# A change to a kernel

A Trainium2 kernel in raw Bass. Each change is traced through the code before it is run; then its result is given, and at the end why.

## The inputs

From the reference program:

~~~python
kernel_name = 'mk_lm_tower_d1_tok_ids1024_r4_69df43'
~~~

The reference program's inputs, by name, type and shape:

~~~text
x: int32 [32, 512]
L0_tok_W: float32 [256, 50257]
L0_attn_Win_f: float32 [1024, 256]
L0_attn_convw_f: float32 [512, 4]
L0_attn_convb_f: float32 [512]
L0_attn_Wx_f: float32 [80, 512]
L0_attn_Wdt_f: float32 [512, 16]
L0_attn_bdt_f: float32 [512]
L0_attn_Alog_f: float32 [512, 32]
L0_attn_Dp_f: float32 [512]
L0_attn_Wout_f: float32 [256, 512]
L0_attn_ln_g_f: float32 [256]
L0_attn_ln_b_f: float32 [256]
L0_attn_Win_b: float32 [1024, 256]
L0_attn_convw_b: float32 [512, 4]
L0_attn_convb_b: float32 [512]
L0_attn_Wx_b: float32 [80, 512]
L0_attn_Wdt_b: float32 [512, 16]
L0_attn_bdt_b: float32 [512]
L0_attn_Alog_b: float32 [512, 32]
L0_attn_Dp_b: float32 [512]
L0_attn_Wout_b: float32 [256, 512]
L0_attn_ln_g_b: float32 [256]
L0_attn_ln_b_b: float32 [256]
L0_attn_Wfuse: float32 [256, 512]
L0_attn_bfuse: float32 [256]
L0_ffn_ln1_weight: float32 [256]
L0_ffn_ln1_bias: float32 [256]
L0_ffn_ln2_weight: float32 [256]
L0_ffn_ln2_bias: float32 [256]
L0_ffn_qkv_weight: float32 [384, 256]
L0_ffn_proj_weight: float32 [256, 256]
L0_ffn_router_weight: float32 [256, 8]
L0_ffn_moe_w1: float32 [8, 256, 512]
L0_ffn_moe_w2: float32 [8, 512, 256]
~~~

## The kernel

This version passes the check below. Parts that the changes do not touch are left out, as marked.

~~~python
import numpy as np
from collections import namedtuple
from contextlib import ExitStack
import concourse.bass as bass
from concourse import mybir
F32 = mybir.dt.float32
F32R = mybir.dt.float32r
BF16 = mybir.dt.bfloat16
I32 = mybir.dt.int32
U32 = mybir.dt.uint32
ALU = mybir.AluOpType
ACT = mybir.ActivationFunctionType
AX_X = mybir.AxisListType.X
P = 128
DM = 256
KD = DM // P
DI = 512
MD = DI // P
NP = MD // 2
NS = 32
RK = 16
NX = 2 * NS + RK
DT_ROWS = (2 * NS, 3 * NS)
NXR = DT_ROWS[1] + RK
TAPS = 4
SEQ = 512
NSEQ = 32
TT = SEQ // P
PAD = TAPS - 1
EPS = 1e-5
DIRS = 2
# ... lines 32 to 35 left out
def mamba_stage(nc, tok_ids, table, w, h1_dram):
    ctx = ExitStack()
    with ctx:
        def sb(name, shape, dt=F32):
            return ctx.enter_context(nc.sbuf_tensor(name, shape, dt))
        def sem(name):
            return ctx.enter_context(nc.semaphore(name))
        win = [[sb(f"win{d}{h}", [P, KD, 2 * DI], F32R) for h in range(2)] for d in range(DIRS)]
        wx = [sb(f"wx{d}", [P, MD, NXR]) for d in range(DIRS)]
        wdt = [sb(f"wdt{d}", [P, DI]) for d in range(DIRS)]
        wdta = [sb(f"wdta{d}", [P, DI]) for d in range(DIRS)]
# ... lines 47 to 61 left out
        ident = sb("ident", [P, P])
        ones = sb("ones", [P, P])
        eps = sb("eps", [P, 1])
# ... lines 65 to 78 left out
        zs = [sb(f"zs{d}", [P, MD, SEQ]) for d in range(DIRS)]
        xd = [sb(f"xd{d}", [P, SEQ]) for d in range(DIRS)]
        bcp = sb("bcp", [NS, SEQ])
        bb = [sb(f"bb{d}", [P, 2, SEQ]) for d in range(DIRS)]
# ... lines 83 to 85 left out
        wk = sb("wk", [P, MD, SEQ])
        yz = sb("yz", [P, MD, SEQ])
        qq = sb("qq", [P, MD, SEQ])
        tp = sb("tp", [P, MD, SEQ])
# ... lines 90 to 95 stand in the diff
        dgt = sb("dgt", [P, MD])
        dct = sb("dct", [P, 1])
        dall = sb("dall", [P, 1])
        live = sb("live", [P, DIRS], I32)
        eh = sq[:, 0, :]
        pj = [ctx.enter_context(nc.psum_tensor(f"pj{i}", [P, SEQ], F32)) for i in range(MD)]
        px = ctx.enter_context(nc.psum_tensor("px", [P, SEQ], F32))
        pss = ctx.enter_context(nc.psum_tensor("pss", [P, SEQ], F32))
        po = [ctx.enter_context(nc.psum_tensor(f"po{i}", [P, SEQ], F32)) for i in range(KD)]
        bc_dram = [nc.dram_tensor(f"bc{d}", [2 * NS, SEQ], F32).ap() for d in range(DIRS)]
# ... lines 106 to 113 stand in the diff
            value = value if isinstance(value, int) else eng.to_reg(value)
            eng.wait_ge(S["c_tab"], 1)
            eng.wait_ge(semaphore, value)
# ... lines 117 to 123 stand in the diff
            k, done = w[d], S[f"ld_w{d}"]
            eng.dma_start(stage(d), k["Win"].rearrange("(k p) e -> p k e", p=P)).then_inc(S[f"ld_win{d}"], 16)
            eng.dma_start(lnb[d][:], k["ln_b"]).then_inc(done, 16)
# ... lines 127 to 129 left out
            for at in DT_ROWS:
                eng.dma_start(wdt[d][at:at + RK, :], k["Wdt"]).then_inc(done, 16)
# ... lines 132 to 137 left out
        def weights_in(eng):
            for d in range(DIRS):
                eng.wait_ge(S[f"ld_w{d}"], 16 * (12 + d))
        @block.sync
        def _(sp):
            sp.dma_start(ids[:], tok_ids).then_inc(S["ld_ids"], 16)
# ... lines 144 to 150 stand in the diff
                sp.dma_start(bb[d][:], bc_dram[d][0:2 * NS:NS, :].partition_broadcast(P)).then_inc(S["bcast"], 16)
            def store_rows(s):
                wait_apart(sp, S["gath"], 16 * TT * (s + 1))
                dst = h1_dram[bass.ds(s * SEQ, SEQ), :].rearrange("(j p) c -> p j c", p=P)
                sp.dma_start(dst, g[:]).then_inc(S["h1_st"], 16)
            def more_states(t, d):
                wait_apart(sp, S["fl_ok"], 3 * t + 3)
                go = sp.value_load(live[0:1, d:d + 1], min_val=0, max_val=1)
                with sp.If(go > 0):
# ... lines 160 to 166 stand in the diff
                            sp.dma_start(bb[1 - d][:, i, :], row.partition_broadcast(P)).then_inc(S["e_bc"], 16)
                        sp.reg_add(sp_count, sp_count, 1)
                    wait_apart(sp, S["e_y"], sp.snap(sp_count) * MD + 1)
                with sp.Else():
                    sp.nop()
# ... lines 172 to 189 left out
        def _(pool):
# ... lines 191 to 205 left out
            def gather(s):
                if not (isinstance(s, int) and s == 0):
                    pool.wait_ge(S["gath"], 16 * TT * s)
                    pool.wait_ge(S["xn_ok"], TT * s)
                    pool.wait_ge(S["h1_st"], 16 * s)
                pool.tensor_copy(idc[:], ids[:, bass.ds(s * TT, TT)]).then_inc(S["idc_ok"], 1)
                wait_apart(pool, S["idc_ok"], s + 1)
                for j in range(TT):
                    pool.indirect_dma_start(out=g[:, j, :], out_offset=None, in_=table,
# ... lines 215 to 221 stand in the diff
                pool.tensor_scalar(nmean[:], mv[:, :, 0], -1.0, 0.0, ALU.mult, ALU.add).then_inc(S["lnv_ok"], 1)
                pool.wait_ge(S["lnv_ok"], 2 * s + 2)
                pool.tensor_tensor(rstd[:], r4[:], neg_half[:], ALU.pow).then_inc(S["lnr_ok"], 1)
                pool.wait_ge(S["lnr_ok"], 2 * s + 1)
                pool.tensor_tensor(shift[:], nmean[:], rstd[:], ALU.mult).then_inc(S["lnr_ok"], 1)
            def row_scale(t):
                pool.wait_ge(S["rv_ok"], t + 1)
                if not (isinstance(t, int) and t == 0):
                    pool.wait_ge(S["fin_ok"], TT * t)
                pool.tensor_tensor(r3[:], r2[:], neg_half[:], ALU.pow).then_inc(S["rr_ok"], 1)
# ... lines 232 to 246 left out
            def scan_inputs(t, d):
                pool.wait_ge(S["dt_ok"], t + 1)
                for m in range(MD):
                    pool.tensor_tensor(wk[:, m, :], v[:, m, :], uc[d][:, m, :], ALU.mult).then_inc(S["dtu_ok"], 1)
                pool.wait_ge(S["bcast"], 16 * (t + 1))
                for m in range(MD):
                    pool.wait_ge(S["dtu_ok"], MD * t + m + 1)
                    if not (isinstance(t, int) and t == 0):
                        pool.wait_ge(S["yz_ok"], NP * (t - 1) + m // 2 + 1)
                    pool.tensor_tensor(tp[:, m, :], wk[:, m, :], bb[d][:, 0, :], ALU.mult).then_inc(S["tp_ok"], 1)
            def add_input(t, d):
                for h in range(NP):
                    mm = slice(2 * h, 2 * h + 2)
                    wait_apart(pool, S["q_ok"], NP * t + h + 1)
                    wait_apart(pool, S["du_ok"], MD * t + 2 * h + 2)
                    pool.wait_ge(S["c_tab"], 1)
# ... lines 263 to 268 stand in the diff
            add_bias(0)
            ln_scale(1)
            scan_inputs(0, 0)
            def slots(s, first):
# ... lines 273 to 288 stand in the diff
                slots(s, False)
            add_rows(2 * NSEQ - 2, 0, NSEQ - 1)
            row_scale(2 * NSEQ - 1)
            add_rows(2 * NSEQ - 1, 1, NSEQ - 1)
            pool.wait_ge(S["acc"], 16 * DIRS * NSEQ)
            pool.wait_ge(S["bias"], 16 * (NSEQ + 1))
            pool.wait_ge(S["gath"], 16 * TT * (NSEQ + 2))
        @block.scalar
        def _(act):
# ... lines 298 to 316 stand in the diff
                    act.wait_ge(S["xt_ps"], KD * s)
                for j in range(TT):
                    act.activation(xn[:, j, :], g[:, j, :], ACT.Identity, bias=shift[:, j:j + 1],
                                   scale=rstd[:, j:j + 1]).then_inc(S["xn_ok"], 1)
            def xt_copy(s):
                for k in range(KD):
                    act.wait_ge(S["xt_ps"], KD * s + k + 1)
                    act.activation(xt[0][:, k, :], pj[k][:], ACT.Copy).then_inc(S["xt_ok"], 1)
            def last_tap_and_bias(t, d, tiles):
                tap = TAPS - 1
                for m in tiles:
# ... lines 328 to 331 left out
                    act.activation(uc[d][:, m, :], pj[m][:], ACT.Identity, bias=convb[d][:, m:m + 1],
                                   scale=convw[d][:, m, tap:tap + 1]).then_inc(S["a_ok"], 1)
# ... lines 334 to 383 left out
            def decays(t, d):
                for m in range(MD):
                    act.wait_ge(S["dt_ok"], t + 1)
                    act.activation(y[:, m, :], v[:, m, :], ACT.Exp, scale=amat[d][:, m, 0:1]).then_inc(S["da_ok"], 1)
            def skip(t, d, tiles):
                for m in tiles:
                    act.wait_ge(S["dtu_ok"], MD * t + m + 1)
                    act.activation(uc[d][:, m, :], uc[d][:, m, :], ACT.Copy, scale=dp[d][:, m:m + 1]
                                   ).then_inc(S["du_ok"], 1)
            def project_copies(t, parts):
                for k in parts:
# ... lines 395 to 401 stand in the diff
                if not (isinstance(t, int) and t < 2):
                    act.wait_ge(S["acc"], 16 * (t - 1))
                for j in range(TT):
                    act.wait_ge(S["f_ps"], 2 * t + j // 2 + 1)
                    act.activation(fb[d][:, j, :], po[j // 2][:, (j % 2) * DM:(j % 2 + 1) * DM], ACT.Copy,
                                   scale=r3[:, j:j + 1]).then_inc(S["fin_ok"], 1)
            def more_states(t, d):
                wait_apart(act, S["fl_ok"], 3 * t + 3)
# ... lines 410 to 439 left out
            def back(t, d, s_next=None):
# ... lines 441 to 459 left out
            back(0, 0, 1)
            def slots(s, first):
                for d in range(DIRS):
                    t = 2 * s + d
                    front(t + 1, 1 - d, not (first and d == 0))
                    more_states(t, d)
                    v_copy(t + 1, 1 - d, range(MD))
                    softplus_abs(t + 1, (0,))
# ... lines 468 to 473 stand in the diff
                    if not (first and d == 0):
                        row_var(t - 1)
                    softplus_log(t + 1, (0,))
                    softplus_sum(t + 1, (1,))
                    softplus_log(t + 1, (1,))
                    if not (first and d == 0):
                        finish(t - 1, 1 - d)
                    back(t + 1, 1 - d, s + 2 if d == 1 else None)
            slots(0, True)
# ... lines 483 to 488 stand in the diff
        def _(pe):
            mm = nc.tensor.matmul
            pe.wait_ge(S["c_tab"], 5)
            def fused_bias():
                weights_in(pe)
                pe.wait_ge(S["rows_ok"], 1)
                for d in range(DIRS):
                    for k in range(KD):
                        mm(po[0][:, 0:DM], fo[:, 0, (d * KD + k) * P:(d * KD + k + 1) * P], wfus[d][:, k, :],
# ... lines 498 to 529 left out
            def dt_proj(t, d):
                pe.wait_ge(S["xd_ok"], t + 1)
                for m in range(MD):
                    pe.wait_ge(S["z_ok"], MD * t + m + 1)
                    rows = slice(DT_ROWS[m % 2], DT_ROWS[m % 2] + RK)
                    mm(pj[m][:], wdt[d][rows, m * P:(m + 1) * P], xd[d][rows, :], start=True, stop=True
                       ).then_inc(S["dt_ps"], 1)
# ... lines 537 to 543 stand in the diff
                pe.wait_ge(S["gt_ok"], 2 * t + 2)
                mm(px[:, 8:8 + MD], ones[:], dgt[:], start=True, stop=True).then_inc(S["cnt_ps"], 1)
            def state_sum(t):
                pe.wait_ge(S["bc_ok"], t + 1)
                if not (isinstance(t, int) and t < 2):
                    pe.wait_ge(S["rv_ok"], t - 1)
                if not (isinstance(t, int) and t == 0):
                    pe.wait_ge(S["q_ok"], NP * t)
                mm(pss[:], smask0[:], bcp[:], start=True, stop=True).then_inc(S["s_ps"], 1)
            def out_proj(t, d, parts):
                for k in parts:
                    if k == 0 and not (isinstance(t, int) and t == 0):
                        pe.wait_ge(S["fin_ok"], TT * t)
                    for m in range(MD):
                        pe.wait_ge(S["yz_ok"], NP * t + m // 2 + 1)
                        i = mm(po[k][:], wout[d][:, m, k * P:(k + 1) * P], yz[:, m, :],
                               start=(m == 0), stop=(m == MD - 1))
                    i.then_inc(S["o_ps"], 1)
            def row_squares(t, last=False):
# ... lines 563 to 575 stand in the diff
                        j = 2 * h + jj
                        for k in range(KD):
                            i = mm(po[h][:, jj * DM:(jj + 1) * DM], fo[:, k, j * P:(j + 1) * P], wfus[d][:, k, :],
                                   start=(k == 0), stop=(k == KD - 1))
                    i.then_inc(S["f_ps"], 1)
            def front(t, d, s_next, turn, back):
# ... lines 582 to 585 left out
                if back > 1:
                    fusion(t - 2, d, (0,))
                dt_proj(t, d)
                if turn:
                    turn_x(s_next)
                if back > 1:
# ... lines 592 to 601 stand in the diff
                if back > 0:
                    out_proj(t - 1, 1 - d, range(1))
                state_sum(t)
                if back > 0:
# ... lines 606 to 613 left out
            def slots(s, first):
                for d in range(DIRS):
                    t = 2 * s + d
                    front(t + 1, 1 - d, s + 1, d == 0, 1 if first and d == 0 else 2)
            slots(0, True)
            with pe.Fori(1, NSEQ) as s:
# ... lines 620 to 625 stand in the diff
            dve.wait_ge(S["c_tab"], 6)
            def split_win(d):
                dve.wait_ge(S[f"ld_win{d}"], 16)
                nc.vector.tensor_copy(win[d][0][:], stage(d)).then_inc(S["split"], 1)
                dve.wait_ge(S["split"], d + 1)
                tt(win[d][1][:], stage(d), win[d][0][:].bitcast(F32), ALU.subtract).then_inc(S["win_ok"], 1)
# ... lines 632 to 642 left out
            def out_weights():
# ... lines 644 to 650 left out
                for d in range(DIRS):
                    for m in range(MD):
                        ts(wout[d][:, m, :], wout[d][:, m, :], wmean[:, d, m:m + 1], None, ALU.subtract)
                    for k in range(KD):
                        ts(wfus[d][:, k, :], wfus[d][:, k, :], lng[d][:, k:k + 1], None, ALU.mult)
                    tt(alb[d][:], almin[d][:], bdt[d][:], ALU.add)
# ... lines 657 to 659 left out
            def ln_stats(s):
                dve.wait_ge(S["gath"], 16 * TT * (s + 1))
                if not (isinstance(s, int) and s == 0):
# ... lines 663 to 670 stand in the diff
            def xt_low(s):
                for k in range(KD):
                    dve.wait_ge(S["xt_ok"], KD * s + k + 1)
                    tt(xt[1][:, k, :], pj[k][:], xt[0][:, k, :].bitcast(F32), ALU.subtract).then_inc(S["xl_ok"], 1)
            def conv(t, d):
                for pair, n in ((0, 0), (0, 1), (0, 2), (1, 0), (1, 1), (1, 2)):
                    tap = TAPS - 2 - n
                    late, early = slice(n + 1, SEQ), slice(0, SEQ - n - 1)
                    to, of = (late, early) if d == 0 else (early, late)
                    for m in (2 * pair, 2 * pair + 1):
# ... lines 681 to 684 left out
                        stt(uc[d][:, m, to], pj[m][:, of], convw[d][:, m, tap:tap + 1], uc[d][:, m, to],
                            ALU.mult, ALU.add).then_inc(S["cv"], 1)
            def bc_product(t, d):
                dve.wait_ge(S["xd_ok"], t + 1)
                if not (isinstance(t, int) and t == 0):
# ... lines 690 to 696 stand in the diff
                if not (isinstance(t, int) and t == 0):
                    dve.wait_ge(S["cnt_ps"], t)
                tt(dgt[:], alb[d][:], px[:, 0:MD], ALU.subtract).then_inc(S["gt_ok"], 1)
                dve.wait_ge(S["gt_ok"], 2 * t + 1)
                stt(dgt[:], dgt[:], DEAD_LOG, alok[d][:], ALU.is_gt, ALU.mult).then_inc(S["gt_ok"], 1)
            def dead_mask(t, d):
                dve.wait_ge(S["cnt_ps"], t + 1)
                nc.vector.tensor_reduce(dct[:], px[:, 8:8 + MD], AX_X, ALU.add).then_inc(S["fl_ok"], 1)
                dve.wait_ge(S["fl_ok"], 3 * t + 1)
                ts(dall[:], dct[:], DI - 0.5, None, ALU.is_gt).then_inc(S["fl_ok"], 1)
                ts(live[0:1, d:d + 1], dct[0:1, :], DI - 0.5, None, ALU.is_le).then_inc(S["fl_ok"], 1)
            def pairs():
# ... lines 709 to 716 stand in the diff
                        ).then_inc(S["g_ok"], 1)
                    dve.wait_ge(S["g_ok"], NP * t + h + 1)
                    tt(wk[:, mm, :], y[:, mm, :], wk[:, mm, :], ALU.subtract).then_inc(S["d0_ok"], 1)
            def softplus_end(t):
                dve.wait_ge(S["d0_ok"], NP * (t + 1))
                stt(v[:], v[:], 0.0, wk[:], ALU.max, ALU.add).then_inc(S["dt_ok"], 1)
            def scan(t, d):
                step = slice(None) if d == 0 else slice(None, None, -1)
                for m in range(MD):
                    dve.wait_ge(S["da_ok"], MD * t + m + 1)
                    dve.wait_ge(S["tp_ok"], MD * t + m + 1)
                    nc.vector.tensor_tensor_scan(tp[:, m, step], y[:, m, step], tp[:, m, step], 0.0, ALU.mult, ALU.add
                                                 ).then_inc(S["h_ok"], 1)
            def dead_part(t, d):
                dve.wait_ge(S["s_ps"], t + 1)
                dve.wait_ge(S["fl_ok"], 3 * t + 2)
                for h, mm in pairs():
                    dve.wait_ge(S["dtu_ok"], MD * t + 2 * h + 2)
                    stt(qq[:, mm, :], over_pair(pss[:]), dall[:], wk[:, mm, :], ALU.mult, ALU.mult
# ... lines 736 to 743 stand in the diff
                step = slice(None) if d == 0 else slice(None, None, -1)
                with dve.If(go > 0):
                    with dve.Fori(1, NS) as n:
                        c = dve.snap(dve_count)
                        if not (isinstance(t, int) and t == 0):
                            dve.wait_ge(S["ss_ps"], t)
                        dve.wait_ge(S["e_bc"], 32 * c + 32)
                        for m in range(MD):
                            at = MD * c + m + 1
# ... lines 753 to 756 left out
                            nc.vector.tensor_tensor_scan(sq[:, 0, step], y[:, m, step], sq[:, 0, step], 0.0, ALU.mult, ALU.add
                                                         ).then_inc(S["e_h"], 1)
                            dve.wait_ge(S["e_h"], at + 1)
                            tt(eh, eh, bb[1 - d][:, 1, :], ALU.mult).then_inc(S["e_hc"], 1)
                            dve.wait_ge(S["e_hc"], at)
                            dve.wait_ge(S[f"mix{m // 2}"], 16 * (t + 1))
                            tt(qq[:, m, :], qq[:, m, :], eh, ALU.add).then_inc(S["e_y"], 1)
                        dve.reg_add(dve_count, dve_count, 1)
                    wait_apart(dve, S["e_y"], dve.snap(dve_count) * MD + 1)
# ... lines 766 to 782 stand in the diff
            dve.nop().then_inc(S["e_y"], 1)
            split_win(0)
            ln_stats(0)
# ... lines 786 to 796 left out
            def slots(s):
                for d in range(DIRS):
# ... lines 799 to 801 left out
                    scan(t, d)
                    if d == 1:
                        ln_stats(s + 2)
# ... lines 805 to 816 stand in the diff
            with dve.Fori(1, NSEQ) as s:
                slots(s)
NCH = 32
BB = 16
NG = 4
NQ = 4
HD = 16
S_A = 32
# ... lines 825 to 829 left out
GD = NG * HD
TOP = 2
PAIR = 512
# ... lines 833 to 835 left out
X_ROWS = NSEQ * SEQ + PAIR
XW = DM + 4
TOKEN, FIRST, AHEAD, SECOND = DM, DM + 1, DM + 2, DM + 3
PICKS = 14
ROUTES = 27
TABLES = 11 + NQ + 2 + 2 * NE + NQ
NTILE = NSEQ * SEQ // P
FF = 512
MF = FF // P
CAP = -(-NSEQ * SEQ * TOP * 5 // (NE * 4))
HALF = 256
# ... lines 847 to 851 left out
def attention_stage(nc, w, h1_dram, out, xd_dram, moe):
    ctx = ExitStack()
    with ctx:
        def sb(name, shape, dt=F32):
            return ctx.enter_context(nc.sbuf_tensor(name, shape, dt))
# ... lines 857 to 861 left out
        ident = moe.ident
# ... lines 863 to 873 left out
        core = [sb(f"a_core{i}", [P, TT, DM]) for i in range(CORES)]
# ... lines 875 to 880 left out
        mx = sb("a_mx", [P, BB, NG])
# ... lines 882 to 887 left out
        st2 = sb("a_st2", [P, TT, 6])
        mv2 = sb("a_mv2", [P, TT, 2])
        ve2 = sb("a_ve2", [P, TT])
        rr2 = sb("a_rr2", [P, TT])
# ... lines 892 to 895 left out
        ones = sb("a_ones", [P, P], BF16)
        before = sb("a_before", [P, P], BF16)
# ... lines 898 to 902 left out
        first = sb("a_first", [P, TT])
# ... lines 904 to 907 left out
        both = sb("a_both", [P, TT, NE], BF16)
        row = sb("a_row", [P, TT, NE])
# ... lines 910 to 915 left out
        same = sb("r_same", [P, P])
# ... lines 917 to 925 left out
        over = sb("r_over", [P, NE, MAX_PAIRS - 1])
        turns = sb("r_turns", [P, NE])
        planf = sb("r_planf", [1, 2, NE])
# ... lines 929 to 936 stand in the diff
        def wait_apart(eng, *waits):
            waits = [(s, v if isinstance(v, int) else eng.to_reg(v)) for s, v in waits]
            eng.wait_ge(S["c0"], 1)
            for semaphore, value in waits:
                if not (isinstance(value, int) and value <= 0):
                    eng.wait_ge(semaphore, value)
# ... lines 943 to 948 left out
        def _(sp):
# ... lines 950 to 972 left out
            def expert_weights():
                for dst, name, of in ((moe.w1s, "moe_w1", "(k p) f -> p k f"), (moe.w2s, "moe_w2", "(m p) c -> p m c")):
                    rows = DM if name == "moe_w1" else FF
# ... lines 976 to 1000 left out
        def _(pool):
# ... lines 1002 to 1005 left out
                pool.memset(tile[:], value).then_inc(S["c0"], 1)
# ... lines 1007 to 1019 left out
            rows = slice(GD, GD + S_A)
# ... lines 1021 to 1050 left out
            def scales1(c):
                wait_apart(pool, (S["st1"], 2 * c + 2), (S["core_ok"], TT * c))
                pool.tensor_scalar(ve[:, 0, :], mv[:, :, 1], 1.0, EPS, ALU.mult, ALU.add).then_inc(S["rq1"], 1)
                pool.tensor_scalar(ve[:, 1, :], mv[:, :, 1], 1.0 + EPS, EPS * EPS, ALU.mult, ALU.add
                                   ).then_inc(S["rq1"], 1)
                pool.wait_ge(S["rq1"], 3 * c + 2)
                pool.tensor_tensor(rs1[:], ve[:], nh[:].unsqueeze(1).to_broadcast([P, 2, TT]), ALU.pow
# ... lines 1058 to 1066 stand in the diff
                pool.wait_ge(S["ve2"], c + 1)
                pool.tensor_tensor(rr2[:], ve2[:], nh[:], ALU.pow).then_inc(S["rr2"], 1)
            def per_row(tile, i):
                return tile[:, 4 * i:4 * i + 4, :].unsqueeze(3).to_broadcast([P, 4, NG, S_A])
            def normalise(c):
                for n, i in enumerate(BANKS):
                    pool.wait_ge(S["rc_ok"], 4 * c + n + 1)
                    pool.tensor_tensor(ss[:, 4 * i:4 * i + 4], ss[:, 4 * i:4 * i + 4], per_row(rs, i),
                                       ALU.mult).then_inc(S["p_ok"], 1)
# ... lines 1076 to 1079 left out
                pool.tensor_tensor(bs[:], hh[:], h1[c % RING][:], ALU.add).then_inc(S["bs_ok"], 1)
# ... lines 1081 to 1087 left out
            def routing_tables():
# ... lines 1089 to 1093 left out
                for q in range(4):
                    rows = slice(S_A * q, S_A * (q + 1))
# ... lines 1096 to 1142 left out
        def _(act):
            act.wait_ge(S["ld_w"], 16 * 5)
            def lt_copy(c):
                for k in range(KD):
                    act.wait_ge(S["t1_ps"], KD * c + k + 1)
                    act.activation(lt[:, k, :], B[k][:], ACT.Identity, bias=lnb[:, 0, k:k + 1],
                                   scale=lnw[:, 0, k:k + 1]).then_inc(S["lt_ok"], 1)
            def q_copy(c, q):
                act.wait_ge(S["qk_ps"], QT * c + q // 2 + 1)
                after(act, "s_ps", 4 * c)
                rows = slice(GD * (q % 2), GD * (q % 2 + 1))
                act.activation(qt[0:GD, :, q, :], B[q // 2][rows, :].rearrange("p (b s) -> p b s", b=BB), ACT.Copy
                               ).then_inc(S["qk_ok"], 1)
            def k_copy(c, heads=range(NG)):
                act.wait_ge(S["qk_ps"], QT * (c + 1))
                after(act, "s_ps", 4 * c)
                for g in heads:
                    act.activation(kb[0:GD, :, g, :], B[2][0:GD, :].rearrange("p (b s) -> p b s", b=BB), ACT.Copy,
                                   scale=gmask[:, g:g + 1]).then_inc(S["qk_ok"], 1)
            def vs_copy(c):
                act.wait_ge(S["qk_ps"], QT * (c + 1))
                after(act, "v_ps", 2 * c)
                each = B[2][GD:P, :].rearrange("p (b s) -> p b s", b=BB).unsqueeze(2)
# ... lines 1166 to 1187 left out
            def x2t_copy(c):
                for k in range(KD):
                    act.wait_ge(S["t2_ps"], KD * c + k + 1)
                    after(act, "lg_ps", c)
                    act.activation(x2t[:, k, :], A[2 + k][:], ACT.Identity, bias=lnb[:, 1, k:k + 1],
                                   scale=lnw[:, 1, k:k + 1]).then_inc(S["x2t_ok"], 1)
# ... lines 1194 to 1240 left out
        def _(pe):
# ... lines 1242 to 1264 left out
            def turn_v(c):
# ... lines 1266 to 1269 left out
                for i in range(2):
                    for bb_ in range(8):
                        b = 8 * i + bb_
                        rows = vs[GD:P, b].rearrange("p g s -> p (g s)")
# ... lines 1274 to 1395 left out
        def _(dve):
            tt, ts, stt = nc.vector.tensor_tensor, nc.vector.tensor_scalar, nc.vector.scalar_tensor_tensor
# ... lines 1398 to 1406 left out
            def normalise(c):
# ... lines 1408 to 1410 left out
                for j in range(TT):
                    ts(core[c % CORES][:, j, :], h1[c % RING][:, j, :], mv[:, j, 0:1], rs1[:, 1, j:j + 1], ALU.subtract, ALU.mult
                       ).then_inc(S["core_ok"], 1)
            def v_copy(c):
                for i in range(2):
                    dve.wait_ge(S["v_ps"], 2 * c + i + 1)
                    after(dve, "av_ps", 2 * c)
                    tt(vb[:, 8 * i:8 * i + 8, :], B[V_BANK[i]][:].rearrange("p (b n) -> p b n", b=8),
                       vmask[:].unsqueeze(1).to_broadcast([P, 8, NG * HD]), ALU.mult).then_inc(S["v_ok"], 1)
            def less_max(c, banks):
                for n in banks:
# ... lines 1422 to 1429 stand in the diff
                       ).then_inc(S["sub_ok"], 1)
            def sums(c):
# ... lines 1432 to 1443 stand in the diff
                    for j in (2 * i, 2 * i + 1):
                        last = stt(hh[:, j, :], core[c % CORES][:, j, :], step[:, c * TT + j:c * TT + j + 1],
                                   A[i][:, (j % 2) * DM:(j % 2 + 1) * DM], ALU.mult, ALU.add)
                    last.then_inc(S["hh_ok"], 1)
            def stats2(c):
                for n, j in enumerate(BANKS):
                    dve.wait_ge(S["hh_ok"], 2 * c + n // 2 + 1)
                    i = nc.vector.bn_stats(st2[:, j, :], hh[:, j, :])
                i.then_inc(S["st2"], 1)
# ... lines 1453 to 1502 left out
            def place(c):
                at = ROUTES * c + PICKS
# ... lines 1505 to 1530 left out
            def slot(c):
                first = isinstance(c, int) and c == 0
# ... lines 1533 to 1563 left out
            def routing():
# ... lines 1565 to 1593 left out
                for i in range(2):
                    part = A[2 + i][:].rearrange("p (t e) -> p t e", e=NE)
                    rows = rank[:, half * i:half * (i + 1), :]
# ... lines 1597 to 1615 left out
def expert_stage(nc, w1_dram, w2_dram, lnw_dram, xd_dram, out, moe):
    ctx = ExitStack()
    with ctx:
        def sb(name, shape, dt=F32):
            return ctx.enter_context(nc.sbuf_tensor(name, shape, dt))
        plan, expert, kept, ident, zero, emptied, w1s, w2s, w1, w2 = moe
# ... lines 1622 to 1637 left out
        S = {n: ctx.enter_context(nc.semaphore("e_" + n)) for n in names}
        block = ctx.enter_context(nc.Block())
        def wait_apart(eng, *waits):
            waits = [(S[s], v if isinstance(v, int) else eng.to_reg(v)) for s, v in waits]
            eng.wait_ge(S["c0"], 1)
            for semaphore, value in waits:
                eng.wait_ge(semaphore, value)
# ... lines 1645 to 1660 left out
        def _(sp):
# ... lines 1662 to 1664 left out
            def turn(pair, i, c, q):
                for n in range(2):
                    sp.wait_ge(S["t_ps"], 2 * q + n + 1)
                    sp.wait_ge(S["slot_ok"], 2 * q + n + 1)
                    rows = xd_dram[bass.ds((2 * pair + i) * X_ROWS + c * PAIR + n * HALF, HALF), :]
# ... lines 1670 to 1755 left out
        def _(act):
# ... lines 1757 to 1762 left out
            def move(q, n):
                act.wait_ge(S["t_ps"], 2 * q + n + 3)
                act.wait_ge(S["xt_ok"], 2 * q + n + 1)
                for k in range(KD):
                    o = act.activation(xf[n][:, k, :], pt[n][:, k, :], ACT.Identity, bias=ln[:, 1, k:k + 1],
                                       scale=ln[:, 0, k:k + 1])
# ... lines 1769 to 1798 left out
        def _(dve):
            tt, ts, stt = nc.vector.tensor_tensor, nc.vector.tensor_scalar, nc.vector.scalar_tensor_tensor
# ... lines 1801 to 1821 left out
                nc.vector.tensor_copy(xt[0][:, :, half], xf[n][:]).then_inc(S["split"], 1)
# ... lines 1823 to 1827 left out
                nc.vector.tensor_copy(a[0][:, m, :], af[:, m, :]).then_inc(S["split"], 1)
# ... lines 1829 to 1848 left out
def build(nc, h, out):
    h1_dram = nc.dram_tensor("h1_rows", [(NSEQ + 2) * SEQ, DM], F32).ap()
    xd_dram = nc.dram_tensor("expert_in", [NE * X_ROWS, XW], F32).ap()
    mamba_w = [{k[:-1]: v for k, v in h.items() if k.endswith(str(d))} for d in range(DIRS)]
    mamba_stage(nc, h["ids"], h["table"], mamba_w, h1_dram)
    with ExitStack() as ctx:
        def sb(name, shape, dt=F32):
            return ctx.enter_context(nc.sbuf_tensor(name, shape, dt))
        moe = ExpertTiles(
# ... lines 1858 to 1860 left out
            ident=sb("ident2", [P, P]),
            zero=sb("r_zero", [P, PAIR // P, XW]),
            emptied=ctx.enter_context(nc.semaphore("r_emptied")),
# ... lines 1864 to 1918 left out
~~~

## The check

Each version is built for the chip and then run in the instruction-level simulator with its race detector on. The run must end, and the outputs must be finite and agree with the reference within bounds. A version can fail by a data race, a semaphore race, a deadlock, NaN or inf, wrong values, a read of memory that it has not written, or a refusal by the build. The simulator fills memory that was never written with NaN and refuses most reads of bytes that still belong to an earlier tile.

## Change 1, to the kernel above

~~~diff
--- before.py
+++ after.py
@@ -90,6 +90,7 @@
         fo = sb("fo", [P, KD, SEQ])
         sq = sb("sq", [P, KD, SEQ])
         r2 = sb("r2", [P, TT])
+        rows2 = sb("rows2", [P, P])
         r3 = sb("r3", [P, TT])
         r4 = sb("r4", [P, TT])
         xmax = sb("xmax", [P, 1])
@@ -106,8 +107,8 @@
         names = """c_tab cv xl_ok ld_win0 ld_win1 ld_w0 ld_w1 ld_ids prep_a win_ok split
           rows_ok prep_w prep_v idc_ok gath bias st_ok lnv_ok lnr_ok xn_ok xt_ps xt_ok
           u_ps a_ok z_ps z_ok uc_ok xd_ps xd_ok bc_ok bcast xd_st dt_ps v_ok vc_ok y_ok l_ok w_ok g_ok
-          d0_ok dt_ok dtu_ok tp_ok da_ok h_ok hc_ok q_ok du_ok mix0 mix1 yv_ok yz_ok xm_ok qd_ps gt_ok ct_ok cnt_ps
-          fl_ok s_ps o_ps fo_ok sq_ok ss_ps rv_ok rr_ok f_ps fin_ok h1_st acc gt2 e_bc e_da e_tp e_h e_hc e_y""".split()
+          d0_ok dt_ok dtu_ok tp_ok da_ok h_ok hc_ok q_ok du_ok mix0 mix1 ms_ok summed yv_ok yz_ok xm_ok qd_ps gt_ok ct_ok cnt_ps
+          fl_ok s_ps o_ps sq_ok ss_ps rc_ok rt_ps rv_ok rr_ok f_ps fin_ok h1_st acc e_bc e_da e_tp e_h e_hc e_y""".split()
         S = {n: sem("m_" + n) for n in names}
         block = ctx.enter_context(nc.Block())
         def wait_apart(eng, semaphore, value):
@@ -117,7 +118,7 @@
         def last_tap(m):
             return 6 * (m // 2) + 5 + m % 2
         def xd_rows(d):
-            return xd[d][2 * NS:NX, :]
+            return xd[d][2 * NS:NXR, :]
         def stage(d):
             return (v, lg)[d][:].rearrange("p m n -> p (m n)").rearrange("p (k e) -> p k e", k=KD)
         def weights(eng, d):
@@ -144,7 +145,7 @@
             weights(sp, 0)
             def broadcast(t, d):
                 if not (isinstance(t, int) and t < 2):
-                    wait_apart(sp, S["hc_ok"], t - 1)
+                    wait_apart(sp, S["hc_ok"], NP * (t - 1))
                 wait_apart(sp, S["xd_ok"], t + 1)
                 sp.dma_start(bc_dram[d], xd[d][0:2 * NS, :]).then_inc(S["xd_st"], 16)
                 sp.wait_ge(S["xd_st"], 16 * (t + 1))
@@ -160,7 +161,7 @@
                     with sp.Fori(1, NS) as n:
                         c = sp.snap(sp_count)
                         if not (isinstance(t, int) and t == 0):
-                            sp.wait_ge(S["hc_ok"], t)
+                            sp.wait_ge(S["hc_ok"], NP * t)
                         wait_apart(sp, S["e_y"], c * MD + 1)
                         for i in range(2):
                             row = bc_dram[d][bass.ds(n + NS * i, 1), :].squeeze(0)
@@ -215,7 +216,7 @@
                                             in_offset=bass.IndirectOffsetOnAxis(ap=idc[:, j:j + 1].bitcast(U32), axis=0)
                                             ).then_inc(S["gath"], 16)
             def ln_scale(s):
-                wait_apart(pool, S["st_ok"], s + 1)
+                wait_apart(pool, S["st_ok"], 2 * s + 2)
                 if not (isinstance(s, int) and s == 0):
                     wait_apart(pool, S["xn_ok"], TT * s)
                 pool.tensor_scalar(r4[:], mv[:, :, 1], 1.0, EPS, ALU.mult, ALU.add).then_inc(S["lnv_ok"], 1)
@@ -263,6 +264,14 @@
                     pool.dma_start(qq[:, mm, :].rearrange("p m n -> p (m n)"),
                                    uc[d][:, mm, :].rearrange("p m n -> p (m n)"), accum_op=ALU.add
                                    ).then_inc(S[f"mix{h}"], 16)
+            def add_states(t):
+                wait_apart(pool, S["hc_ok"], NP * t + 1)
+                wait_apart(pool, S["ms_ok"], t + 1)
+                wait_apart(pool, S["mix1"], 16 * (t + 1))
+                pool.wait_ge(S["c_tab"], 1)
+                pool.dma_start(tp[:, 2:MD, :].rearrange("p m n -> p (m n)"),
+                               qq[:, 2:MD, :].rearrange("p m n -> p (m n)"), accum_op=ALU.add
+                               ).then_inc(S["summed"], 16)
             gather(0)
             ln_scale(0)
             gather(1)
@@ -273,16 +282,17 @@
                 for d in range(DIRS):
                     t = 2 * s + d
                     add_input(t, d)
+                    add_states(t)
+                    if d == 0:
+                        gather(s + 2)
+                    else:
+                        ln_scale(s + 2)
+                    if not (first and d == 0):
+                        row_scale(t - 1)
                     if not first:
                         add_rows(t - 2, d, s - 1)
                     if d == 0:
                         add_bias(s + 1)
-                    else:
-                        ln_scale(s + 2)
-                    if not (first and d == 0):
-                        row_scale(t - 1)
-                    if d == 0:
-                        gather(s + 2)
                     scan_inputs(t + 1, 1 - d)
             slots(0, True)
             with pool.Fori(1, NSEQ) as s:
@@ -298,19 +308,23 @@
             weights(act, 1)
             def scan_weights():
                 for d in range(DIRS):
-                    act.activation(wdta[d][2 * NS:NX, :], wdt[d][2 * NS:NX, :], ACT.Abs).then_inc(S["prep_a"], 1)
+                    for at in DT_ROWS:
+                        act.activation(wdta[d][at:at + RK, :], wdt[d][at:at + RK, :], ACT.Abs).then_inc(S["prep_a"], 1)
                 act.wait_ge(S["prep_v"], 2 * DIRS)
                 for d in range(DIRS):
                     act.activation(amat[d][:], amat[d][:], ACT.Exp).then_inc(S["prep_a"], 1)
-                act.wait_ge(S["prep_a"], 2 * DIRS)
+                act.wait_ge(S["prep_a"], 3 * DIRS)
                 for d in range(DIRS):
                     act.activation(amat[d][:], amat[d][:], ACT.Copy, scale=-1.0).then_inc(S["prep_a"], 1)
-                act.wait_ge(S["prep_a"], 3 * DIRS)
+                act.wait_ge(S["prep_a"], 4 * DIRS)
             def row_var(t):
-                act.wait_ge(S["ss_ps"], t + 1)
+                act.wait_ge(S["rt_ps"], t + 1)
                 if not (isinstance(t, int) and t == 0):
                     act.wait_ge(S["rr_ok"], t)
-                act.activation(r2[:], pss[:, 0:TT], ACT.Identity, bias=eps[:], scale=1.0 / DM).then_inc(S["rv_ok"], 1)
+                act.activation(r2[:], pss[:, P:2 * P:P // TT], ACT.Copy).then_inc(S["rv_ok"], 1)
+            def row_mean(t):
+                act.wait_ge(S["ss_ps"], t + 1)
+                act.activation(rows2[:], pss[:, 0:P], ACT.Identity, bias=eps[:], scale=1.0 / DM).then_inc(S["rc_ok"], 1)
             def ln_apply(s):
                 act.wait_ge(S["lnr_ok"], 2 * s + 2)
                 if not (isinstance(s, int) and s == 0):
@@ -395,7 +409,7 @@
                     act.wait_ge(S["o_ps"], KD * t + k + 1)
                     if not (isinstance(t, int) and t == 0):
                         act.wait_ge(S["f_ps"], 2 * t)
-                    act.activation(fo[:, k, :], po[k][:], ACT.Copy).then_inc(S["fo_ok"], 1)
+                    act.activation(fo[:, k, :], po[k][:], ACT.Copy)
                     act.activation(sq[:, k, :], po[k][:], ACT.Square).then_inc(S["sq_ok"], 1)
             def finish(t, d):
                 act.wait_ge(S["rr_ok"], t + 1)
@@ -468,6 +482,8 @@
                     if d == 0:
                         xt_copy(s + 1)
                     softplus_exp(t + 1, (0,))
+                    if not (first and d == 0):
+                        row_mean(t - 1)
                     softplus_abs(t + 1, (1,))
                     softplus_sum(t + 1, (0,))
                     softplus_exp(t + 1, (1,))
@@ -483,6 +499,7 @@
             with act.Fori(1, NSEQ) as s:
                 slots(s, False)
             project_copies(2 * NSEQ - 1, range(KD))
+            row_mean(2 * NSEQ - 1)
             row_var(2 * NSEQ - 1)
             finish(2 * NSEQ - 1, 1)
         @block.tensor
@@ -537,7 +554,8 @@
             def dead_sums(t, d):
                 pe.wait_ge(S["xm_ok"], t + 1)
                 for m in range(MD):
-                    i = mm(px[:, m:m + 1], wdta[d][2 * NS:NX, m * P:(m + 1) * P], xmax[2 * NS:NX, :],
+                    rows = slice(DT_ROWS[m % 2], DT_ROWS[m % 2] + RK)
+                    i = mm(px[:, m:m + 1], wdta[d][rows, m * P:(m + 1) * P], xmax[rows, :],
                            start=True, stop=True)
                 i.then_inc(S["qd_ps"], 1)
             def dead_count(t):
@@ -563,13 +581,16 @@
                 pe.wait_ge(S["sq_ok"], KD * (t + 1))
                 if not last:
                     pe.wait_ge(S["q_ok"], NP * (t + 2))
-                for j in range(TT):
-                    for k in range(KD):
-                        i = mm(pss[:, j:j + 1], sq[:, k, j * P:(j + 1) * P], ones[:, 0:1],
+                group = P // TT
+                for k in range(KD):
+                    for j in range(TT):
+                        i = mm(pss[j * group:(j + 1) * group, 0:P], ones[:, 0:group], sq[:, k, j * P:(j + 1) * P],
                                start=(k == 0), stop=(k == KD - 1))
                 i.then_inc(S["ss_ps"], 1)
+            def turn_squares(t):
+                pe.wait_ge(S["rc_ok"], t + 1)
+                nc.tensor.transpose(pss[:, P:2 * P], rows2[:], ident[:]).then_inc(S["rt_ps"], 1)
             def fusion(t, d, halves=range(2)):
-                pe.wait_ge(S["fo_ok"], KD * (t + 1))
                 pe.wait_ge(S["sq_ok"], KD * (t + 1))
                 for h in halves:
                     for jj in range(2):
@@ -592,10 +613,12 @@
                     fusion(t - 2, d, (1,))
                     row_squares(t - 2)
                 if isinstance(t, int) and t == 0:
-                    pe.wait_ge(S["prep_a"], DIRS)
+                    pe.wait_ge(S["prep_a"], 2 * DIRS)
                     pe.wait_ge(S["win_ok"], DIRS)
                 pe.wait_ge(S["xl_ok"], KD * (s_next + 1))
                 in_proj(t + 1, 1 - d, 0, range(2))
+                if back > 1:
+                    turn_squares(t - 2)
                 dead_sums(t, d)
                 in_proj(t + 1, 1 - d, 0, range(2, MD))
                 dead_count(t)
@@ -620,6 +643,7 @@
                 slots(s, False)
             fusion(2 * NSEQ - 1, 1)
             row_squares(2 * NSEQ - 1, True)
+            turn_squares(2 * NSEQ - 1)
         @block.vector
         def _(dve):
             tt, ts, stt = nc.vector.tensor_tensor, nc.vector.tensor_scalar, nc.vector.scalar_tensor_tensor
@@ -663,8 +687,8 @@
                     dve.wait_ge(S["xn_ok"], TT * s)
                 for j in range(TT):
                     i = nc.vector.bn_stats(stats[:, j, :], g[:, j, :])
-                i.then_inc(S["gt2"], 1)
-                wait_apart(dve, S["gt2"], s + 1)
+                i.then_inc(S["st_ok"], 1)
+                wait_apart(dve, S["st_ok"], 2 * s + 1)
                 for j in range(TT):
                     i = nc.vector.bn_aggr(mv[:, j, :], stats[:, j, :])
                 i.then_inc(S["st_ok"], 1)
@@ -690,7 +714,7 @@
                     dve.wait_ge(S["s_ps"], t)
                     dve.wait_ge(S["qd_ps"], t)
                 tt(bcp[:], px[NS:2 * NS, :], xd[d][0:NS, :], ALU.mult).then_inc(S["bc_ok"], 1)
-                nc.vector.tensor_reduce(xmax[2 * NS:NX, :], xd_rows(d), AX_X, ALU.max,
+                nc.vector.tensor_reduce(xmax[2 * NS:NXR, :], xd_rows(d), AX_X, ALU.max,
                                         apply_absolute_value=True).then_inc(S["xm_ok"], 1)
             def dead_test(t, d):
                 dve.wait_ge(S["qd_ps"], t + 1)
@@ -709,8 +733,9 @@
                 return [(h, slice(2 * h, 2 * h + 2)) for h in range(NP)]
             def over_pair(row):
                 return row.unsqueeze(1).to_broadcast([P, 2, SEQ])
-            def softplus(t):
-                for h, mm in pairs():
+            def softplus(t, halves=range(NP)):
+                for h in halves:
+                    mm = slice(2 * h, 2 * h + 2)
                     dve.wait_ge(S["w_ok"], NP * t + h + 1)
                     dve.wait_ge(S["l_ok"], NP * t + h + 1)
                     stt(wk[:, mm, :], wk[:, mm, :], 1.0, lg[:, mm, :], ALU.subtract, ALU.subtract
@@ -736,8 +761,8 @@
                         ).then_inc(S["q_ok"], 1)
             def outputs(t, d):
                 dve.wait_ge(S["h_ok"], MD * (t + 1))
-                tt(tp[:], tp[:], bb[d][:, 1, :].unsqueeze(1).to_broadcast([P, MD, SEQ]), ALU.mult
-                   ).then_inc(S["hc_ok"], 1)
+                for h, mm in reversed(pairs()):
+                    tt(tp[:, mm, :], tp[:, mm, :], over_pair(bb[d][:, 1, :]), ALU.mult).then_inc(S["hc_ok"], 1)
             def more_states(t, d):
                 wait_apart(dve, S["fl_ok"], 3 * t + 3)
                 go = dve.value_load(live[0:1, d:d + 1], min_val=0, max_val=1)
@@ -766,17 +791,19 @@
                 with dve.Else():
                     dve.nop()
             def sums(t):
-                for h, mm in pairs():
-                    dve.wait_ge(S["hc_ok"], t + 1)
-                    dve.wait_ge(S[f"mix{h}"], 16 * (t + 1))
-                    tt(tp[:, mm, :], tp[:, mm, :], qq[:, mm, :], ALU.add).then_inc(S["yv_ok"], 1)
-            def gate(t, d):
-                if not (isinstance(t, int) and t == 0):
-                    dve.wait_ge(S["o_ps"], KD * t)
-                dve.wait_ge(S["z_ok"], MD * (t + 1))
-                for h, mm in pairs():
-                    dve.wait_ge(S["yv_ok"], NP * t + h + 1)
-                    tt(yz[:, mm, :], tp[:, mm, :], zs[d][:, mm, :], ALU.mult).then_inc(S["yz_ok"], 1)
+                dve.wait_ge(S["hc_ok"], NP * (t + 1))
+                dve.wait_ge(S["mix0"], 16 * (t + 1))
+                tt(tp[:, 0:2, :], tp[:, 0:2, :], qq[:, 0:2, :], ALU.add).then_inc(S["yv_ok"], 1)
+            def gate(t, d, h):
+                if h == 0:
+                    if not (isinstance(t, int) and t == 0):
+                        dve.wait_ge(S["o_ps"], KD * t)
+                    dve.wait_ge(S["z_ok"], MD * (t + 1))
+                    dve.wait_ge(S["yv_ok"], t + 1)
+                else:
+                    dve.wait_ge(S["summed"], 16 * (t + 1))
+                mm = slice(2 * h, 2 * h + 2)
+                tt(yz[:, mm, :], tp[:, mm, :], zs[d][:, mm, :], ALU.mult).then_inc(S["yz_ok"], 1)
             dve_count = dve.alloc_register("dve_states")
             dve.reg_mov(dve_count, 0)
             dve.nop().then_inc(S["e_h"], 1)
@@ -805,12 +832,15 @@
                     bc_product(t + 1, 1 - d)
                     outputs(t, d)
                     more_states(t, d)
+                    dve.nop().then_inc(S["ms_ok"], 1)
                     if d == 0:
                         xt_low(s + 1)
                     sums(t)
-                    gate(t, d)
+                    gate(t, d, 0)
                     dead_test(t + 1, 1 - d)
-                    softplus(t + 1)
+                    softplus(t + 1, (0,))
+                    gate(t, d, 1)
+                    softplus(t + 1, (1,))
                     dead_mask(t + 1, 1 - d)
                     softplus_end(t + 1)
             slots(0)
@@ -929,8 +959,8 @@
         zero = moe.zero
         A = [ctx.enter_context(nc.psum_tensor(f"a_pa{i}", [P, SEQ], F32)) for i in range(4)]
         B = [ctx.enter_context(nc.psum_tensor(f"a_pb{i}", [P, SEQ], F32)) for i in range(4)]
-        names = """c0 ld_w ld_h0 ld_h1 ld_h2 ld_h3 st1 rq1 core_ok root_ok step_ok t1_ps lt_ok qk_ps qk_ok v_ps v_ok s_ps mx_ok
-          sub_ok ex_ok su_ok rc_ok p_ok pt_ps pt_ok av_ps ao_ok pr_ps hh_ok bs_ok st2 ve2 rr2 x2_ok t2_ps x2t_ok
+        names = """c0 ld_w ld_h0 ld_h1 ld_h2 ld_h3 st1 rq1 core_ok root_ok t1_ps lt_ok qk_ps qk_ok v_ps v_ok s_ps red
+          sub_ok ex_ok rc_ok p_ok pt_ps pt_ok av_ps ao_ok pr_ps hh_ok bs_ok st2 ve2 rr2 x2_ok t2_ps x2t_ok
           lg_ps lg_ok st_b rt rk_ps od_ok scat ld_e tab tot_ok seq counted few_ok kept_ps plan_ok zst hi_ok low_ok""".split()
         S = {n: ctx.enter_context(nc.semaphore("a_" + n)) for n in names}
         block = ctx.enter_context(nc.Block())
@@ -1058,9 +1088,9 @@
                                    ).then_inc(S["rq1"], 1)
                 pool.wait_ge(S["rq1"], 3 * c + 3)
                 pool.tensor_tensor(root[:], ve[:, 1, :], rs1[:, 1, :], ALU.mult).then_inc(S["root_ok"], 1)
-                pool.wait_ge(S["root_ok"], c + 1)
+                pool.wait_ge(S["root_ok"], 2 * c + 1)
                 pool.tensor_tensor(step[:, c * TT:(c + 1) * TT], root[:], rs1[:, 0, :], ALU.mult
-                                   ).then_inc(S["step_ok"], 1)
+                                   ).then_inc(S["root_ok"], 1)
             def scales2(c):
                 wait_apart(pool, (S["st2"], 2 * c + 2), (S["x2_ok"], TT * c))
                 pool.tensor_scalar(ve2[:], mv2[:, :, 1], 1.0, EPS, ALU.mult, ALU.add).then_inc(S["ve2"], 1)
@@ -1422,8 +1452,8 @@
                     i = BANKS[n]
                     each = A[i][:].rearrange("p (b g t) -> p b g t", b=4, g=NG)
                     dve.wait_ge(S["s_ps"], 4 * c + n + 1)
-                    nc.vector.tensor_reduce(mx[:, 4 * i:4 * i + 4, :], each, AX_X, ALU.max).then_inc(S["mx_ok"], 1)
-                    dve.wait_ge(S["mx_ok"], 4 * c + n + 1)
+                    nc.vector.tensor_reduce(mx[:, 4 * i:4 * i + 4, :], each, AX_X, ALU.max).then_inc(S["red"], 1)
+                    dve.wait_ge(S["red"], 8 * c + n + 1)
                     after(dve, "pt_ps", 4 * c)
                     tt(ss[:, 4 * i:4 * i + 4], each,
                        mx[:, 4 * i:4 * i + 4, :].unsqueeze(3).to_broadcast([P, 4, NG, S_A]), ALU.subtract
@@ -1432,12 +1462,12 @@
                 for n, i in enumerate(BANKS):
                     dve.wait_ge(S["ex_ok"], 4 * c + n + 1)
                     nc.vector.tensor_reduce(sm[:, 4 * i:4 * i + 4, :], ss[:, 4 * i:4 * i + 4], AX_X, ALU.add
-                                            ).then_inc(S["su_ok"], 1)
-                    dve.wait_ge(S["su_ok"], 4 * c + n + 1)
+                                            ).then_inc(S["red"], 1)
+                    dve.wait_ge(S["red"], 8 * c + n + 5)
                     nc.vector.reciprocal(rs[:, 4 * i:4 * i + 4, :], sm[:, 4 * i:4 * i + 4, :]).then_inc(S["rc_ok"], 1)
             def add_projection(c):
                 dve.wait_ge(S["core_ok"], TT * (c + 1))
-                dve.wait_ge(S["step_ok"], c + 1)
+                dve.wait_ge(S["root_ok"], 2 * c + 2)
                 for n, i in enumerate((1, 0)):
                     dve.wait_ge(S["pr_ps"], 2 * c + n + 1)
                     after(dve, "bs_ok", c)
~~~

### Trace

1. The hunks, in order.
- `rows2` [P, P] is new SBUF, 512 bytes per partition.
- Names: `fo_ok` and `gt2` go; `ms_ok`, `summed`, `rc_ok`, `rt_ps` come.
- `xd_rows` becomes rows 64:112. SP waits on `hc_ok` are scaled by NP. `ln_scale` waits `2 * s + 2`.
- `add_states` is new: a Pool accumulate DMA into `tp[:, 2:MD]`. The Pool slot is reordered.
- `scan_weights` takes Abs on both row groups; `prep_a` counts change.
- `row_mean` is new, and `row_var` reads strided columns of `pss`. `fo` copies lose their increment.
- `dead_sums` alternates rows 64:80 and 96:112, all into `px`. `row_squares` writes quadrants of `pss`. `turn_squares` is new.
- - DVE: `outputs`, `gate` and `softplus` are split, `ln_stats` and `sums` change; `ms_ok` comes from a nop.
- Attention: `root_ok` absorbs `step_ok`; `red` absorbs `mx_ok` and `su_ok`.

2. Semaphore names and space. The mamba list now holds 79 names, two more than before, far from 256. No printed line still uses `fo_ok`, `gt2`, `step_ok`, `mx_ok` or `su_ok`. The SBUF total cannot be formed, and growth is 512 bytes.

3. `prep_a`. The Abs loops give 2 × 2 = 4, Exp brings 6, Copy brings 8. The Activation waits are `3 * DIRS` = 6 and `4 * DIRS` = 8. PE waits `2 * DIRS` = 4, which only the four Abs increments can supply first. These agree.

4. `st_ok`. For s = 0, bn_stats gives 1, the wait is `2 * s + 1` = 1, bn_aggr gives 2, and Pool waits for 2. For s = 33 the values are 67 and 68. They match.

5. `hc_ok`. `outputs` adds two per t, h = 1 first. SP `broadcast(t)` waits 2(t - 1), so `outputs(t - 2)` is done with the same `bb[d]`. `more_states` waits 2t before overwriting `bb[1 - d]`. `sums` waits 2(t + 1). `add_states` waits 2t + 1, exactly the h = 1 product it adds onto. The reversed order is needed, and it is present.

6. Does `ms_ok`, on a sequencer-only nop, fire early? The Trainium skill's PSUM page warns that a nop's increment is not a completion signal. The producers here are the `qq` additions in `more_states`. With states live, `wait_apart(dve, S["e_y"], dve.snap(dve_count) * MD + 1)` precedes the nop, so they are complete. With none live nothing was written. The `outputs` write is covered by `hc_ok`, and the accumulated input by `mix1` at 16(t + 1). The DMA therefore starts on finished bytes.

7. What follows that DMA? `gate(t, d, 1)` waits `summed` 16(t + 1) before reading `tp[:, 2:4]`. Pool's `scan_inputs(t + 1)` overwrites m = 2, 3 only at `yz_ok` 2t + 2, the second gate. The next `dead_part` writes `qq` after that gate in DVE order. `sums` touches only `tp[:, 0:2]`, so the two additions are disjoint. One `summed` DMA is in flight at a time.

8. Can the new order deadlock? Take t = 2. Pool: `add_input(2)`, `add_states(2)` (needs DVE `more_states(2)`), `gather(3)`, `row_scale(1)`. DVE after `ms_ok`: `xt_low(2)`, `sums`, `gate 0`, `dead_test(3)`, `softplus(3, (0,))`, then `gate 1`.
The half-0 logarithm follows `row_var(1)` on Activation, which needs `rt_ps` 2. PE gives it after `row_squares(1)` (`q_ok` 6, from `dead_part(2)`), an `in_proj` that needs `xl_ok` 6, and `rc_ok` 2. `row_mean(1)` needs only `ss_ps` 2. `xt_low(2)` stands before the gate, and `add_states(2)` does not wait for `row_var`. No printed edge returns.
`gather(s + 2)` precedes DVE's `ln_stats(s + 2)` in the next direction; `store_rows(s + 1)` has its call in left-out lines.

9. Are the squared sums right? For each j, `ones[:, 0:32]` against 128 columns writes partitions 32j:32j+32, columns 0:128. With k outer, four groups are open in one bank, but each occupies its own quadrant and the zero region is bank × quadrant, so k = 1 accumulates properly. These are full-K matmuls differing by column tile, which may share a bank. After the transpose, column 32j holds rows j*128 + n; `P:2 * P:P // TT` picks 128, 160, 192, 224. Scale and eps are applied in `row_mean`. The value equals the old one.

10. `pss` and `rows2` hazards. `turn_squares` waits `rc_ok`, so Activation has finished reading the bank. `row_var` waits `rt_ps`. `state_sum(t)` waits `rv_ok` t - 1, hence `row_var(t - 2)` and the earlier `row_mean(t - 2)`. `row_mean` rewrites `rows2` only after Activation has passed the preceding `rt_ps`. At the end, t = 63 gives `ss_ps`, `rc_ok` and `rt_ps` 64 each. No gap is found.

11. `fo_ok` removed: `fo[:, k]` is issued directly before `sq[:, k]` on Activation, a strict FIFO, and the later instruction carries the increment. `fusion` waits `sq_ok` 2(t + 1). Nothing printed opens a hole.

12. `xd_rows` now reads rows 80:96. The writers of `xd` and of the `wx` gap columns are left out, so their contents cannot be settled. A NaN in those rows would not mix across partitions in the reduction, and `dead_sums` does not read `xmax` 80:96. Rows 96:112 are already read by `dt_proj`.

13. `dead_sums` by hand. m = 0: `wdta[64:80]`, output `px[:, 0:1]`. m = 1: `wdta[96:112]`, output `px[:, 1:2]`. m = 2 returns to row 64, m = 3 to row 96. The values are right, since both groups hold the same projection. Each matmul has K = 16, so row groups 2 and 3 alternate. All four outputs cover the four quadrants of one bank, `px`. Does anything separate m = 0 from m = 1? The loop body has no wait; only `i.then_inc(S["qd_ps"], 1)` follows the last.
The Trainium skill's PSUM page says different row tiles cannot access the same bank at the same time, and that software must synchronise them. It reports a collision, or silently wrong sums at 1–2 columns; here each output is one column. The TensorE page says matmuls in distinct row groups run concurrently, starting about 4 ns apart. Queue order thus does not suffice.
`dt_proj` uses the same alternation but sends each m to its own `pj[m]`. The old `dead_sums` stayed in 64:80. This conflict is open at each call.

14. Attention. `root_ok` goes 2c + 1, 2c + 2, and both waits match. `red`: maxima reach 8c + 4, sums 8c + 8. `less_max(c + 1)` waits for `pt_ps` of c, which needs `sums(c)`, so the counts cannot interleave across chunks.

15. Weighing. Semaphore counts, the split gate, the accumulate DMA and the transposed sums all close. What remains is step 13: unordered matmuls of different row tiles writing the one `px` bank, first met at `dead_sums(0, 0)`. The forecast is a PSUM bank conflict; the doubt is whether the detector models row tiles, since the arithmetic itself is otherwise correct.

Verdict before the run: it fails with a data race (chance of passing: 48 in 100).

### Result

The version failed with a data race.

~~~text
PsumBankConflict: PSUM bank conflict (core 0): PE WRITE(px) and the earlier PE WRITE(px) both use PSUM bank 4, partitions 0-31, and nothing orders them: the earlier instruction is PE instruction #82 and engine PE is only synchronized with PE instructions through #67. PSUM collision: two Tensor Engine matmuls from different row tiles (stationary operands at SBUF partitions 64 and 96, tiling mode 32x128) write the same PSUM bank quadrant (partitions 0-127 and 0-127) without ordering. The PE array runs different row tiles of one tiling mode concurrently; on trn2 this is NRT error 1004 (PSUM_COLLISION) at 4 or more fp32 columns per matmul and silently wrong sums at 1-2 columns.
Prior Instruction I-1998 :  PE Matmult wait:S[m_xm_ok]>=1 out=[dt.float32@px_set:[[512, 128], [1, 1]]] in=[dt.float32@xmax_set+64:[[1, 16], [1, 1]], dt.float32@wdta0_set+32768:[[512, 16], [1, 128]]] start_tensor_calc=True stop_tensor_calc=True tile_size=(32, 128) tile_position=(64, 0) 
Current Instruction I-1999 :  PE Matmult out=[dt.float32@px_set+1:[[512, 128], [1, 1]]] in=[dt.float32@xmax_set+96:[[1, 16], [1, 1]], dt.float32@wdta0_set+49280:[[512, 16], [1, 128]]] start_tensor_calc=True stop_tensor_calc=True tile_size=(32, 128) tile_position=(96, 0) 
~~~

## Trying a fix

Step 13 found this. The message's prior I-1998 is m = 0, stationary rows at 64 into `px` column 0; current I-1999 is m = 1, rows at 96 into column 1, synchronized only through #67. One row tile suffices; its matmuls then follow queue order.

~~~diff
--- before.py
+++ after.py
@@ -555,5 +555,5 @@
                 pe.wait_ge(S["xm_ok"], t + 1)
                 for m in range(MD):
-                    rows = slice(DT_ROWS[m % 2], DT_ROWS[m % 2] + RK)
+                    rows = slice(DT_ROWS[0], DT_ROWS[0] + RK)
                     i = mm(px[:, m:m + 1], wdta[d][rows, m * P:(m + 1) * P], xmax[rows, :],
                            start=True, stop=True)
~~~

All four matmuls of `dead_sums` now use rows 64:80 and one row tile, with the same sums, since both groups hold the same projection. Counts and space stay as they were; the widened reduction and second `wdta` group remain written. `dt_proj` still alternates, but into separate `pj` banks. The remaining risk is a fault that the early stop hid, in the accumulate DMA, the transposed squares or the renamed counts; none was found by hand. Chance of passing: 77 in 100.

The patched version passed the check.

The run confirms that one row tile in `dead_sums` removes the conflict, and no later fault stopped the check; the patched version was not run on a chip. The patch cures the fault and adds no wait. It gives up the alternation of row groups in this loop, so the `wdta` copy on rows 96:112 and `xmax` rows 80:112 have no printed reader left. No other printed place needs mending.

## Why change 1 failed

The rule that decides the case is the one step 13 takes from the Trainium skill's PSUM page: software must order writes of different row tiles to one bank, because TensorE queue order does not. Before the change, `wdta[d][2 * NS:NX, ...]` and `xmax[2 * NS:NX, :]` kept the whole loop in one row tile. A chip would be harmed: each output is one column, where the page reports silently wrong sums.

The trace in hindsight. The forecast was right, and step 13 decided it.

Step 14 is false in its reason: "so the counts cannot interleave across chunks". In `less_max`, the reduction that increments `red` and the wait `8 * c + n + 1` both come before the `pt_ps` wait, so that wait cannot hold the first increment back. The order comes from the DVE call order, which is left out.

The result settles the doubt of step 15: the detector does model row tiles. Step 12 rested on left-out writers of `xd`, and step 8 partly on a left-out call of `store_rows`. The patched version keeps the split gate, the accumulate DMA, the transposed sums and the wider `xd_rows`, and it passed with them; no run tested any of these alone.

To carry over. When a change makes small-K matmuls alternate between start partitions such as 64 and 96, check that matmuls of different row tiles of one tiling mode do not write one PSUM bank quadrant without a wait or an explicit drain between them, since TensorE queue order is not enough.
